# A change to a kernel

A Trainium2 kernel in Tile for eight cores. Each change is traced through the code before it is run; then its result is given, and at the end why.

## The inputs

From the reference program:

~~~python
kernel_name = 'mk_adaln_d1_jaxref_r8_f36996'
_drawn_inputs = setup_float32
def setup_float32(seed: int=0):
    np.random.seed(seed)
    _w = jnp.asarray
    def _L0_attn_setup():
        import jax, jax.numpy as jnp
        import numpy as np
        NH = 16
        key = jax.random.key(0)
        ks = jax.random.split(key, 5)
        B, T, D = (2, 256, 256)
        scale = 0.02
        return {'x': jax.random.normal(ks[0], (B, T, D), dtype=jnp.float32), 'Wq': jax.random.normal(ks[1], (D, D), dtype=jnp.float32) * scale, 'Wk': jax.random.normal(ks[2], (D, D), dtype=jnp.float32) * scale, 'Wv': jax.random.normal(ks[3], (D, D), dtype=jnp.float32) * scale, 'Wo': jax.random.normal(ks[4], (D, D), dtype=jnp.float32) * scale}
    _L0_attn_in = _L0_attn_setup()
    def _L0_ffn_setup():
        import jax, jax.numpy as jnp
        import numpy as np
        TOP_K = 2
        key = jax.random.key(0)
        ks = jax.random.split(key, 5)
        B, S, D, F, E = (2, 128, 256, 512, 8)
        scale_in = 1.0 / np.sqrt(D)
        scale_f = 1.0 / np.sqrt(F)
        return {'hidden_states': jax.random.normal(ks[0], (B, S, D), dtype=jnp.float32), 'gate_w': jax.random.normal(ks[1], (D, E), dtype=jnp.float32) * scale_in, 'w1': jax.random.normal(ks[2], (E, D, F), dtype=jnp.float32) * scale_in, 'w3': jax.random.normal(ks[3], (E, D, F), dtype=jnp.float32) * scale_in, 'w2': jax.random.normal(ks[4], (E, F, D), dtype=jnp.float32) * scale_f}
    _L0_ffn_in = _L0_ffn_setup()
    _L0_c = _w((lambda *s: np.random.randn(*s).astype(np.float32) * 0.05)(4, 256))
    _L0_wmod = _w((lambda *s: np.random.randn(*s).astype(np.float32) * 0.05)(256, 6 * 256) * 256 ** (-0.5))
    _d = {'L0_attn_x': _L0_attn_in['x'], 'L0_attn_Wq': _L0_attn_in['Wq'], 'L0_attn_Wk': _L0_attn_in['Wk'], 'L0_attn_Wv': _L0_attn_in['Wv'], 'L0_attn_Wo': _L0_attn_in['Wo'], 'L0_ffn_gate_w': _L0_ffn_in['gate_w'], 'L0_ffn_w1': _L0_ffn_in['w1'], 'L0_ffn_w3': _L0_ffn_in['w3'], 'L0_ffn_w2': _L0_ffn_in['w2'], 'L0_c': _L0_c, 'L0_wmod': _L0_wmod}
    _x0 = _d['L0_attn_x']
    _d['L0_attn_x'] = jax.random.normal(jax.random.fold_in(jax.random.key(0), 1), (4, 512, 256), dtype=_x0.dtype)
    del _x0
    return _d
def setup_float32(seed=0):
    import zlib
    import numpy as np
    out = dict(_drawn_inputs(seed))
    spreads = {}
    factors = {'L0_attn_Wq': 8.0, 'L0_attn_Wk': 8.0, 'L0_attn_Wv': 8.0, 'L0_attn_Wo': 8.0}
    for name, (base, spread) in spreads.items():
        noise = np.random.default_rng([zlib.crc32(name.encode()), seed]).standard_normal(out[name].shape)
        drawn = base * np.exp(spread * noise) if base else spread * noise
        out[name] = jnp.asarray(drawn.astype(out[name].dtype))
    for name, factor in factors.items():
        out[name] = (out[name] * factor).astype(out[name].dtype)
    return out
def setup_inputs():
    return {k: jnp.asarray(v).astype(jnp.bfloat16) for k, v in setup_float32(0).items()}
~~~

## The kernel

This version passes the check below.

~~~python
import numpy as np
import ml_dtypes
import concourse.bass as bass
from concourse import mybir
F32 = mybir.dt.float32
BF16 = mybir.dt.bfloat16
ACT = mybir.ActivationFunctionType
ALU = mybir.AluOpType
AX = mybir.AxisListType
NE = 8
def input_shard_spec():
    return {
        "L0_attn_x": (("core_a", "core_b"), None, None),
        "L0_c": (("core_a", "core_b"), None),
    }
def kernel(tc, ins, outs):
    nc = tc.nc
    x, c = ins["L0_attn_x"], ins["L0_c"]
    wq, wk, wv, wo = (ins["L0_attn_W" + n] for n in "qkvo")
    gw, w1, w3, w2 = (ins["L0_ffn_" + n] for n in ("gate_w", "w1", "w3", "w2"))
    wmod = ins["L0_wmod"]
    out = outs[0]
    p = np.arange(128)
    k32 = np.arange(32)
    cb = np.zeros((128, 456), np.float32)
    cb[:, 0:128] = np.eye(128)
    cb[:, 128:136] = np.arange(8)[None, :]
    cb[:, 136:264] = (p[:, None] < p[None, :])
    cb[:, 264:328] = np.arange(1, 65)[None, :]
    cbt = nc.inline_tensor(cb.astype(ml_dtypes.bfloat16), name="const_bf")
    ce = np.zeros((32, 11, 128), np.float32)
    for g in range(4):
        ce[:, g, :] = (p[None, :] == 32 * g + k32[:, None])
        ce[g, 4, :] = (p // 32 == g)
        ce[g, 5, :] = np.where(p >= 32 * (g + 1), -30000.0, 0.0)
    ce[:, 6, 0:32] = np.where(k32[None, :] > k32[:, None], -30000.0, 0.0)
    ce[:, 6, 32:64] = np.where(k32[None, :] < k32[:, None], -30000.0, 0.0)
    for par in range(2):
        ce[par, 7 + par, :] = -1.0
        ce[par, 9 + par, :] = -1.0
        for g in range(1, 4):
            ce[2 + g, 9 + par, :] = (p // 32 == g)
    cet = nc.inline_tensor(np.tile(ce.reshape(32, 11 * 128), (4, 1)).astype(ml_dtypes.bfloat16), name="const_mask")
    cf = np.zeros((2, 128, 6), np.float32)
    even = ((p // 16) % 2 == 0).astype(np.float32)
    for h in range(2):
        cf[h, :, 0] = 0.25 * even
        cf[h, :, 1] = 0.25 * (1 - even)
        cf[h, :, 2] = h
        cf[h, :, 3] = 1 - h
        cf[h, :, 4] = -30000.0 * (1 - h)
        cf[h, :, 5] = -30000.0 * h
    cft = nc.inline_tensor(cf.reshape(256, 6), name="const_f")
    pid = nc.sync.partition_id()
    h = nc.sync.snap(pid % 2)
    with (
        tc.sbuf_pool(name="sb", bufs=1) as sb,
        tc.sbuf_pool(name="wk", bufs=3) as wkp,
        tc.psum_pool(name="psA", bufs=6) as psA,
        tc.psum_pool(name="psB", bufs=2) as psB,
    ):
        def pa(dt=F32, n=512):
            return psA.tile([128, n], dt, name="pa", tag="a")
        def pb(shape, dt=F32):
            return psB.tile(shape, dt, name="pb", tag="b")
        dz = sb.tile([128, 512], BF16, name="dz")
        nc.vector.memset(dz[:], 0.0)
        def keep_warm(n, cols=512):
            t = pb([128, 512])
            for _ in range(n):
                nc.tensor.matmul(t[:, 0:cols], lhsT=dz[:, 0:128], rhs=dz[:, 0:cols], start=True, stop=True)
        xb = sb.tile([128, 4, 256], BF16, name="xb")
        cbs = sb.tile([128, 456], BF16, name="cbs")
        ces = sb.tile([128, 11, 128], BF16, name="ces")
        cfs = sb.tile([128, 6], F32, name="cfs")
        wn = sb.tile([128, 4, 2, 256], BF16, name="wn")
        cT = sb.tile([128, 2], BF16, name="cT")
        wm = sb.tile([128, 2, 1536], BF16, name="wm")
        gws = sb.tile([128, 2, 8], BF16, name="gws")
        xr = x[0]
        offs = [h * 128, (1 - h) * 128, (3 - h) * 128, (2 - 2 * h) * 128]
        for i in range(4):
            nc.sync.dma_start(out=xb[:, i, :], in_=xr[bass.ds(offs[i], 128), :])
        wmr = wmod.rearrange("(k p) n -> p k n", p=128)
        nc.scalar.dma_start(out=cT[:], in_=c[0, :].rearrange("(k p) -> p k", p=128))
        nc.scalar.dma_start(out=wn[:, 1], in_=wk.rearrange("(k p) i -> p k i", p=128))
        nc.scalar.dma_start(out=wn[:, 0], in_=wq.rearrange("(k p) i -> p k i", p=128))
        nc.gpsimd.dma_start(out=cbs[:], in_=cbt[:, :])
        nc.scalar.dma_start(out=wm[:, :, 0:512], in_=wmr[:, :, 0:512])
        nc.sync.dma_start(out=cfs[:], in_=cft[bass.ds(h * 128, 128), :])
        nc.sync.dma_start(out=ces[:].rearrange("p a b -> p (a b)"), in_=cet[:, :])
        nc.sync.dma_start(out=wn[:, 2], in_=wv.rearrange("(k p) i -> p k i", p=128))
        nc.gpsimd.dma_start(out=gws[:], in_=gw.rearrange("(k p) e -> p k e", p=128))
        nc.sync.dma_start(out=wm[:, :, 512:1536], in_=wmr[:, :, 512:1536])
        nc.sync.dma_start(out=wn[:, 3], in_=wo.rearrange("(k p) i -> p k i", p=128))
        w1s, w3s, w2s = [], [], []
        for e in range(NE):
            a = sb.tile([128, 2, 512], BF16, name=f"w1_{e}")
            b = sb.tile([128, 2, 512], BF16, name=f"w3_{e}")
            d = sb.tile([128, 4, 256], BF16, name=f"w2_{e}")
            nc.sync.dma_start(out=a[:], in_=w1[e].rearrange("(k p) f -> p k f", p=128))
            nc.sync.dma_start(out=b[:], in_=w3[e].rearrange("(k p) f -> p k f", p=128))
            nc.sync.dma_start(out=d[:], in_=w2[e].rearrange("(k p) f -> p k f", p=128))
            w1s.append(a); w3s.append(b); w2s.append(d)
        ident = cbs[:, 0:128]
        iota8 = cbs[:, 128:136]
        before = cbs[:, 136:264]
        iota64 = cbs[:, 264:328]
        order = tc.manual_schedule(engines={mybir.EngineType.PE})
        order.__enter__()
        keep_warm(11)
        warm = sb.tile([128, 1], F32, name="warm")
        nc.gpsimd.memset(warm[:], 0.0)
        nc.scalar.activation(warm[:], warm[:], ACT.Tanh)
        th = sb.tile([128, 2], F32, name="th")
        sc = sb.tile([128, 2], BF16, name="sc")
        nc.scalar.activation(th[:], cT[:], ACT.Tanh, scale=0.5)
        nc.vector.tensor_scalar(th[:], th[:], 0.5, 0.5, ALU.mult, ALU.add)
        nc.vector.tensor_tensor(sc[:], th[:], cT[:], ALU.mult)
        modp = pb([128, 12])
        mod = sb.tile([128, 12], F32, name="mod")
        def mod_cols(js):
            for j in js:
                for k in range(2):
                    nc.tensor.matmul(modp[:, j:j + 1], lhsT=wm[:, k, j * 128:(j + 1) * 128],
                                     rhs=sc[:, k:k + 1], start=(k == 0), stop=(k == 1))
        wT = sb.tile([128, 4, 2, 256], BF16, name="wT")
        def wtrans(w, src):
            t = pb([128, 2, 256], BF16)
            for k in range(2):
                for oc in range(2):
                    nc.tensor.transpose(t[:, k, oc * 128:(oc + 1) * 128],
                                        src[:, oc, k * 128:(k + 1) * 128], ident)
            nc.scalar.copy(wT[:, w], t[:])
        st = sb.tile([128, 4, 6], F32, name="st")
        mv = sb.tile([128, 4, 2], F32, name="mv")
        rs = sb.tile([128, 4], F32, name="rs")
        mhalf = sb.tile([128, 4], F32, name="mhalf")
        nc.gpsimd.memset(mhalf[:], -0.5)
        xn = sb.tile([128, 4, 256], BF16, name="xn")
        hT = sb.tile([128, 2, 512], BF16, name="hT")
        def rstd(dst, var, n):
            t = wkp.tile([128, n], F32, name="rt", tag=f"rt{n}")
            nc.vector.tensor_scalar(t[:], var, 1e-5, None, ALU.add)
            nc.gpsimd.tensor_tensor(dst, t[:], mhalf[:, 0:n], ALU.pow)
        for i in range(4):
            nc.vector.bn_stats(st[:, i, :], xb[:, i, :])
            nc.vector.bn_aggr(mv[:, i, :], st[:, i, :])
        for w in (1, 0):
            wtrans(w, wn[:, w])
        keep_warm(2)
        mod_cols(range(4))
        nc.vector.tensor_copy(mod[:, 0:2], modp[:, 0:2])
        nc.vector.tensor_scalar(mod[:, 2:4], modp[:, 2:4], 1.0, None, ALU.add)
        keep_warm(2)
        wtrans(2, wn[:, 2])
        rstd(rs[:], mv[:, :, 1], 4)
        nmr = sb.tile([128, 4], F32, name="nmr")
        nc.vector.scalar_tensor_tensor(nmr[:], mv[:, :, 0], -1.0, rs[:], ALU.mult, ALU.mult)
        tps = [pa(BF16, 512) for _ in range(2)]
        for i in range(4):
            if i % 2 == 0:
                nc.vector.tensor_scalar(xn[:, i, :], xb[:, i, :], mv[:, i, 0:1], rs[:, i:i + 1],
                                        ALU.subtract, ALU.mult)
            else:
                nc.scalar.activation(xn[:, i, :], xb[:, i, :], ACT.Identity, scale=rs[:, i:i + 1],
                                     bias=nmr[:, i:i + 1])
            for k in range(2):
                nc.tensor.transpose(tps[k][:, i * 128:(i + 1) * 128], xn[:, i, k * 128:(k + 1) * 128], ident)
        keep_warm(1)
        nc.vector.tensor_scalar(hT[:, 0, :], tps[0][:], mod[:, 2:3], mod[:, 0:1], ALU.mult, ALU.add)
        nc.scalar.activation(hT[:, 1, :], tps[1][:], ACT.Identity, scale=mod[:, 3:4], bias=mod[:, 1:2])
        KT = sb.tile([128, 2, 512], BF16, name="KT")
        Qm = sb.tile([128, 2, 2, 3, 128], BF16, name="Qm")
        Va = sb.tile([128, 4, 16, 17], BF16, name="Va")
        Vx = sb.tile([128, 2, 272], BF16, name="Vx")
        nc.gpsimd.memset(Va[:], 1.0)
        mt = sb.tile([128, 2, 3, 4, 32], BF16, name="mt")
        mT = sb.tile([128, 2, 3, 128], BF16, name="mT")
        nc.gpsimd.memset(mt[:], 0.0)
        for g in range(1, 4):
            nc.gpsimd.memset(mt[0:32 * g, :, :, :, 2 + g], -30000.0)
        def qkproj(cc):
            kp = pa()
            qp = pa()[:, 0:256].rearrange("p (s t) -> p s t", s=2)
            for k in range(2):
                nc.tensor.matmul(qp, lhsT=wT[:, 0, k, cc * 128:(cc + 1) * 128],
                                 rhs=hT[:, k, :].rearrange("p (a b t) -> p a b t", a=2, b=2)[:, :, 0],
                                 start=(k == 0), stop=(k == 1))
            nc.vector.tensor_scalar(Qm[:, 0, cc, 0:2, :], qp, cfs[:, 0:1], None, ALU.mult)
            nc.scalar.activation(Qm[:, 1, cc, 0:2, :], qp, ACT.Copy, scale=cfs[:, 1:2])
            for k in range(2):
                nc.tensor.matmul(kp[:], lhsT=wT[:, 1, k, cc * 128:(cc + 1) * 128], rhs=hT[:, k, :],
                                 start=(k == 0), stop=(k == 1))
            nc.scalar.copy(KT[:, cc], kp[:])
            Qc = Qm[:, :, cc]
            nc.gpsimd.tensor_scalar(Qc[:, :, 2], Qc[:, :, 0], cfs[:, 2:3], None, ALU.mult)
            nc.vector.scalar_tensor_tensor(Qc[:, :, 2], Qc[:, :, 1], cfs[:, 3:4], Qc[:, :, 2], ALU.mult, ALU.add)
        def vproj():
            for b2 in range(2):
                vp = pa().rearrange("p (b o) -> p b o", b=2)
                for i in range(2):
                    for k in range(2):
                        t0 = (2 * b2 + i) * 128
                        nc.tensor.matmul(vp[:, i, :], lhsT=hT[:, k, t0:t0 + 128], rhs=wT[:, 2, k, :],
                                         start=(k == 0), stop=(k == 1), skip_group_check=True)
                nc.scalar.copy(Va[:, 2 * b2:2 * b2 + 2, :, 0:16], vp.rearrange("p b (h d) -> p b h d", h=16))
            for sl in range(2):
                nc.gpsimd.tensor_scalar(Vx[:, sl, :], Va[:, 3].rearrange("p h d -> p (h d)"),
                                        cfs[:, 2 + sl:3 + sl], None, ALU.mult)
        def clamp(dst, src, shape, nm):
            m = sb.tile(shape, F32, name=nm + "m")
            s = sb.tile(shape, F32, name=nm + "s")
            nc.vector.tensor_scalar(m[:], src, -0.25, -1.0, ALU.min, ALU.mult)
            nc.vector.scalar_tensor_tensor(m[:], src, 0.25, m[:], ALU.max, ALU.max)
            nc.gpsimd.tensor_scalar(s[:], src, 0.0, 2.0, ALU.is_ge, ALU.mult)
            nc.gpsimd.tensor_scalar(s[:], s[:], -1.0, None, ALU.add)
            nc.gpsimd.tensor_tensor(dst, s[:], m[:], ALU.mult)
        ga = sb.tile([128, 2], F32, name="ga")
        gb = sb.tile([128, 256], F32, name="gb")
        wog = sb.tile([128, 2, 256], BF16, name="wog")
        scb = sb.tile([128, 2, 128], BF16, name="scb")
        def mod_rest():
            modp2 = pb([128, 12])
            for j in range(4, 10):
                for k in range(2):
                    nc.tensor.matmul(modp2[:, j:j + 1], lhsT=wm[:, k, j * 128:(j + 1) * 128],
                                     rhs=sc[:, k:k + 1], start=(k == 0), stop=(k == 1))
            mr = sb.tile([128, 6], F32, name="mr")
            nc.scalar.copy(mr[:], modp2[:, 4:10])
            nc.gpsimd.tensor_copy(mod[:, 6:8], mr[:, 2:4])
            nc.gpsimd.tensor_scalar(mod[:, 8:10], mr[:, 4:6], 1.0, None, ALU.add)
            clamp(ga[:], mr[:, 0:2], [128, 2], "ga")
            for oc in range(2):
                nc.gpsimd.tensor_scalar(wog[:, oc, :], wn[:, 3, oc, :], ga[:, oc:oc + 1], None, ALU.mult)
            wtrans(3, wog[:])
            nc.gpsimd.tensor_copy(scb[:], sc[:].unsqueeze(2).to_broadcast([128, 2, 128]))
            gbp = pb([128, 256])
            for k in range(2):
                nc.tensor.matmul(gbp[:], lhsT=scb[:, k, :], rhs=wm[:, k, 1280:1536], start=(k == 0), stop=(k == 1))
            gbs = sb.tile([128, 256], F32, name="gbraw")
            nc.scalar.copy(gbs[:], gbp[:])
            clamp(gb[:], gbs[:], [128, 256], "gb")
        mpa = sb.tile([128, 2, 4, 2], F32, name="mpa")
        mpd = sb.tile([128, 2, 4, 2, 2], F32, name="mpd")
        mpx = sb.tile([128, 2, 4, 2], F32, name="mpx")
        def kblk(r0, cc, kb, n=1):
            return KT[r0:r0 + 32, cc, kb * 128:(kb + n) * 128]
        def mmt(r0, o, l, r, st, sp):
            return lambda: nc.tensor.matmul(o, lhsT=l, rhs=r, start=st, stop=sp, tile_position=(r0, 0),
                                            skip_group_check=True)
        def p1(kind, cc, rp):
            mm = []
            rgs = (2 * rp, 2 * rp + 1)
            bk = {rg: pa() for rg in rgs}
            def score(rg, par, c0, c1, slot, kb, st, sp):
                r0 = 32 * rg
                mm.append(mmt(r0, bk[rg][:, c0:c1], Qm[r0:r0 + 32, par, cc, slot, :],
                              KT[r0:r0 + 32, cc, kb * 128:kb * 128 + c1 - c0], st, sp))
            if kind == "a":
                for par in range(2):
                    for rg in rgs:
                        score(rg, par, par * 256, par * 256 + 256, 1, 0, par == 0, True)
            elif kind == "x":
                for par in range(2):
                    for rg in rgs:
                        score(rg, par, par * 128, par * 128 + 128, 2, 3, par == 0, True)
            else:
                for rg in rgs:
                    r0 = 32 * rg
                    mm.append(mmt(r0, bk[rg][:].rearrange("p (c t) -> p c t", c=4), ces[r0:r0 + 32, 4, :],
                                  ces[r0:r0 + 32, 5, :].unsqueeze(1).to_broadcast([32, 4, 128]), True, False))
                for g in range(4):
                    for rg in rgs:
                        r0 = 32 * rg
                        o = bk[rg][:].rearrange("p (c t) -> p c t", c=4)[:, :, 32 * g:32 * g + 32]
                        mm.append(mmt(r0, o, ces[r0:r0 + 32, g, :],
                                      ces[r0:r0 + 32, 6, 0:32].unsqueeze(1).to_broadcast([32, 4, 32]), False, False))
                for sl in range(2):
                    for par in range(2):
                        for rg in rgs:
                            c0 = (sl * 2 + par) * 128
                            score(rg, par, c0, c0 + 128, sl, 2 * sl, False, True)
            def fin():
                for rg in rgs:
                    if kind == "a":
                        d, n, q = mpa[:, cc, rg], 512, 2
                    elif kind == "x":
                        d, n, q = mpx[:, cc, rg], 256, 2
                    else:
                        d, n, q = mpd[:, cc, rg].rearrange("p a b -> p (a b)"), 512, 4
                    nc.vector.tensor_reduce(d, bk[rg][:, 0:n].rearrange("p (q s) -> p q s", q=q), AX.X, ALU.max)
            return mm, fin
        Ps = {}
        def p2(kind, cc, rp):
            mm = []
            rgs = (2 * rp, 2 * rp + 1)
            bk = {rg: pa() for rg in rgs}
            nb = 1 if kind == "x" else 2
            for b2 in range(nb):
                for rg in rgs:
                    r0 = 32 * rg
                    kb, sl = {"a": (b2, 1), "x": (3, 2), "d": (2 * b2, b2)}[kind]
                    mm.append(mmt(r0, bk[rg][:, b2 * 256:b2 * 256 + 256], KT[r0:r0 + 32, cc, kb * 128:kb * 128 + 128],
                                  Qm[r0:r0 + 32, :, cc, sl, :], b2 == 0, False))
            if kind == "d":
                for g in range(4):
                    for rg in rgs:
                        r0 = 32 * rg
                        o = bk[rg][:].rearrange("p (c t) -> p c t", c=4)[:, :, 32 * g:32 * g + 32]
                        mm.append(mmt(r0, o, ces[r0:r0 + 32, g, :],
                                      ces[r0:r0 + 32, 6, 32:64].unsqueeze(1).to_broadcast([32, 4, 32]), False, False))
            for par in range(2):
                for rg in rgs:
                    r0 = 32 * rg
                    o = bk[rg][:, 0:nb * 256].rearrange("p (a b t) -> p a b t", a=nb, b=2)[:, :, par]
                    if kind == "d":
                        l, r = ces[r0:r0 + 32, 9 + par, :], mT[r0:r0 + 32, cc, 0:2, :]
                    elif kind == "a":
                        l, r = ces[r0:r0 + 32, 7 + par, :], mT[r0:r0 + 32, cc, 1, :].unsqueeze(1).to_broadcast([32, 2, 128])
                    else:
                        l, r = ces[r0:r0 + 32, 7 + par, :], mT[r0:r0 + 32, cc, 2:3, :]
                    mm.append(mmt(r0, o, l, r, False, True))
            def fin():
                for rg in rgs:
                    P = wkp.tile([128, nb * 256], BF16, name="P" + kind, tag="P" + kind, bufs=8)
                    nc.scalar.activation(P[:], bk[rg][:, 0:nb * 256], ACT.Exp)
                    Ps[kind, cc, rg] = P
            return mm, fin
        def run(*units):
            n = max(len(u[0]) for u in units)
            for i in range(n):
                for u in units:
                    for m in u[0][i * len(u[0]) // n:(i + 1) * len(u[0]) // n]:
                        m()
            for u in units:
                u[1]()
        def combine(cc):
            mm = wkp.tile([128, 3, 4, 2], F32, name="mm", tag="mm")
            f = lambda t: t.rearrange("p a b -> p (a b)")
            nc.vector.tensor_tensor(mm[:, 2], mpd[:, cc, :, 1, :], mpa[:, cc], ALU.max)
            nc.vector.scalar_tensor_tensor(mm[:, 0], mpx[:, cc], cfs[:, 4:5], mpd[:, cc, :, 0, :], ALU.add, ALU.max)
            nc.vector.scalar_tensor_tensor(f(mm[:, 1]), f(mpx[:, cc]), cfs[:, 5:6], f(mm[:, 2]), ALU.add, ALU.max)
            nc.vector.tensor_scalar(f(mm[:, 2]), f(mm[:, 0]), cfs[:, 2:3], None, ALU.mult)
            nc.vector.scalar_tensor_tensor(f(mm[:, 2]), f(mm[:, 1]), cfs[:, 3:4], f(mm[:, 2]), ALU.mult, ALU.add)
            nc.vector.tensor_copy(mt[:, cc, :, :, 0:2], mm[:])
            yield
            t = pb([128, 3, 128], BF16)
            for sl in range(3):
                nc.tensor.transpose(t[:, sl], mt[:, cc, sl].rearrange("p g x -> p (g x)"), ident)
            nc.scalar.copy(mT[:, cc], t[:])
        Os = {}
        def pv(kind, cc, col, sl, V, first, last):
            for rg in range(4):
                for par in range(2):
                    hd = cc * 8 + rg * 2 + par
                    o = sl * 136 + (rg * 2 + par) * 17
                    n0 = (col * 2 + par) * 128
                    nc.tensor.matmul(Os[cc][:, o:o + 17], lhsT=Ps[kind, cc, rg][:, n0:n0 + 128],
                                     rhs=V[:, hd * 17:(hd + 1) * 17], start=first and rg == 0 and par == 0,
                                     stop=last, skip_group_check=True)
        zz = sb.tile([128, 2, 256], BF16, name="zz")
        def norm(cc):
            den = wkp.tile([128, 16], F32, name="den", tag="den")
            Ov = Os[cc][:].rearrange("p (s h d) -> p s h d", s=2, h=8)
            dv = den[:].rearrange("p (s h) -> p s h", s=2)
            nc.vector.reciprocal(dv, Ov[:, :, :, 16])
            for sl in range(2):
                nc.vector.tensor_tensor(zz[:, sl, cc * 128:(cc + 1) * 128].rearrange("p (h d) -> p h d", h=8),
                                        Ov[:, sl, :, 0:16], dv[:, sl].unsqueeze(2).to_broadcast([128, 8, 16]), ALU.mult)
        Vf = [Va[:, i].rearrange("p h d -> p (h d)") for i in range(4)]
        x2 = sb.tile([128, 2, 256], F32, name="x2")
        mine = sb.tile([128, 2, 256], BF16, name="mine")
        def chain(s):
            z = zz[:, s]
            zT = wkp.tile([128, 2, 128], BF16, name="zT", tag="zT")
            t = pb([128, 2, 128], BF16)
            for k in range(2):
                nc.tensor.transpose(t[:, k, :], z[:, k * 128:(k + 1) * 128], ident)
            nc.vector.tensor_copy(zT[:], t[:])
            yield
            ap = pb([128, 256])
            for k in range(2):
                nc.tensor.matmul(ap[:], lhsT=zT[:, k, :], rhs=wT[:, 3, k, :], start=(k == 0), stop=(k == 1))
            nc.vector.tensor_tensor(x2[:, s, :], ap[:], xb[:, 2 * s, :], ALU.add)
            st2 = wkp.tile([128, 6], F32, name="st2", tag="st2")
            mv2 = wkp.tile([128, 2], F32, name="mv2", tag="mv2")
            rs2 = wkp.tile([128, 1], F32, name="rs2", tag="rs2")
            xn2 = wkp.tile([128, 256], BF16, name="xn2", tag="xn2")
            h2 = wkp.tile([128, 2, 128], BF16, name="h2", tag="h2")
            nc.vector.bn_stats(st2[:], x2[:, s, :])
            nc.vector.bn_aggr(mv2[:], st2[:])
            rstd(rs2[:], mv2[:, 1:2], 1)
            nc.vector.tensor_scalar(xn2[:], x2[:, s, :], mv2[:, 0:1], rs2[:], ALU.subtract, ALU.mult)
            yield
            t = pb([128, 2, 128], BF16)
            for k in range(2):
                nc.tensor.transpose(t[:, k, :], xn2[:, k * 128:(k + 1) * 128], ident)
            for k in range(2):
                nc.vector.tensor_scalar(h2[:, k, :], t[:, k, :], mod[:, 8 + k:9 + k], mod[:, 6 + k:7 + k],
                                        ALU.mult, ALU.add)
            yield
            lp = pb([128, 8])
            for k in range(2):
                nc.tensor.matmul(lp[:], lhsT=h2[:, k, :], rhs=gws[:, k, :], start=(k == 0), stop=(k == 1))
            lg = wkp.tile([128, 8], F32, name="lg", tag="lg")
            m8 = wkp.tile([128, 8], F32, name="m8", tag="m8")
            i8 = wkp.tile([128, 8], mybir.dt.uint32, name="i8", tag="i8")
            i8f = wkp.tile([128, 8], F32, name="i8f", tag="i8f")
            ex = wkp.tile([128, 8], F32, name="ex", tag="ex")
            dn = wkp.tile([128, 8], F32, name="dn", tag="dn")
            sm = wkp.tile([128, 1], F32, name="sm", tag="sm")
            nm = wkp.tile([128, 1], F32, name="nm", tag="nm")
            oh = wkp.tile([128, 2, 8], BF16, name="oh", tag="oh")
            sel = wkp.tile([128, 8], BF16, name="sel", tag="sel")
            posm = wkp.tile([128, 8], BF16, name="posm", tag="posm")
            cmb = wkp.tile([128, 8], BF16, name="cmb", tag="cmb")
            G = wkp.tile([128, 8, 64], BF16, name="G", tag="G", bufs=2)
            GW = wkp.tile([128, 8, 64], BF16, name="GW", tag="GW", bufs=2)
            nc.vector.tensor_copy(lg[:], lp[:])
            nc.vector.max(m8[:], lg[:])
            nc.vector.max_index(i8[:], m8[:], lg[:])
            nc.vector.tensor_copy(i8f[:], i8[:])
            for j in range(2):
                nc.vector.tensor_scalar(oh[:, j], iota8, i8f[:, j:j + 1], None, ALU.is_equal)
            nc.vector.tensor_tensor(sel[:], oh[:, 0], oh[:, 1], ALU.add)
            yield
            pp = pb([128, 8])
            nc.tensor.matmul(pp[:], lhsT=before, rhs=sel[:], start=True, stop=True)
            nc.vector.scalar_tensor_tensor(posm[:], pp[:], 1.0, sel[:], ALU.add, ALU.mult)
            nc.vector.tensor_tensor(G[:], iota64.unsqueeze(1).to_broadcast([128, 8, 64]),
                                    posm[:].unsqueeze(2).to_broadcast([128, 8, 64]), ALU.is_equal)
            nc.vector.tensor_scalar(nm[:], m8[:, 0:1], -0.5, None, ALU.mult)
            nc.scalar.activation(ex[:], m8[:], ACT.Tanh, bias=nm[:], scale=0.5)
            nc.vector.tensor_scalar(dn[:], ex[:], -1.0, 1.0, ALU.mult, ALU.add)
            nc.vector.reciprocal(dn[:], dn[:])
            nc.vector.scalar_tensor_tensor(ex[:], ex[:], 1.0, dn[:], ALU.add, ALU.mult)
            nc.vector.tensor_reduce(sm[:], ex[:], AX.X, ALU.add)
            nc.vector.reciprocal(sm[:], sm[:])
            nc.vector.tensor_scalar(ex[:, 0:2], ex[:, 0:2], sm[:], None, ALU.mult)
            nc.vector.tensor_scalar(cmb[:], oh[:, 0], ex[:, 0:1], None, ALU.mult)
            nc.vector.scalar_tensor_tensor(cmb[:], oh[:, 1], ex[:, 1:2], cmb[:], ALU.mult, ALU.add)
            nc.gpsimd.tensor_tensor(GW[:], G[:], cmb[:].unsqueeze(2).to_broadcast([128, 8, 64]), ALU.mult)
            yield
            X = wkp.tile([128, 2, 512], BF16, name="X", tag="X", bufs=2)
            Gf = G[:].rearrange("p e c -> p (e c)")
            GWf = GW[:].rearrange("p e c -> p (e c)")
            GT = wkp.tile([128, 4, 128], BF16, name="GT", tag="GT", bufs=2)
            xg = [pa() for _ in range(2)]
            for k in range(2):
                nc.tensor.matmul(xg[k][:], lhsT=xn2[:, k * 128:(k + 1) * 128], rhs=Gf, start=True, stop=True)
            nc.vector.tensor_scalar(X[:, 0], xg[0][:], mod[:, 8:9], mod[:, 6:7], ALU.mult, ALU.add)
            nc.scalar.activation(X[:, 1], xg[1][:], ACT.Identity, scale=mod[:, 9:10], bias=mod[:, 7:8])
            XG[s] = (X, GT)
            yield
            gt = pb([128, 4, 128], BF16)
            for pr in range(4):
                nc.tensor.transpose(gt[:, pr], GWf[:, pr * 128:(pr + 1) * 128], ident)
            nc.vector.tensor_copy(GT[:], gt[:])
        XG = {}
        def ffn(s):
            X, GT = XG[s]
            hids = []
            ys = []
            def down(pr):
                yp = pa(n=256)
                for f in range(4):
                    for i in range(2):
                        nc.tensor.matmul(yp[64 * i:64 * i + 64, :], lhsT=hids[pr][:, i, f, :],
                                         rhs=w2s[2 * pr + i][:, f, :], start=(f == 0), stop=(f == 3),
                                         tile_position=(0, 64 * i), skip_group_check=True)
                y = wkp.tile([128, 256], BF16, name="y", tag="y", bufs=8)
                nc.vector.tensor_tensor(y[:], yp[:], gb[:], ALU.mult)
                ys.append(y)
            def up(e):
                pr, i = divmod(e, 2)
                if i == 0:
                    hids.append(wkp.tile([128, 2, 4, 64], BF16, name="hid", tag="hid", bufs=8))
                hid = hids[pr]
                gu = pa().rearrange("p (w f c) -> p w f c", w=2, f=4)
                for w, ws in ((0, w1s[e]), (1, w3s[e])):
                    for f in range(4):
                        for k in range(2):
                            nc.tensor.matmul(gu[:, w, f], lhsT=ws[:, k, f * 128:(f + 1) * 128],
                                             rhs=X[:, k, e * 64:(e + 1) * 64], start=(k == 0), stop=(k == 1),
                                             skip_group_check=True)
                sg = wkp.tile([128, 4, 64], BF16, name="sg", tag="sg", bufs=8)
                nc.scalar.activation(sg[:], gu[:, 0], ACT.Silu)
                nc.vector.tensor_tensor(hid[:, i], gu[:, 1], sg[:], ALU.mult)
            def scatter():
                acc = pb([128, 256])
                for pr in range(4):
                    nc.tensor.matmul(acc[:], lhsT=GT[:, pr], rhs=ys[pr][:], start=(pr == 0), stop=(pr == 3))
                nc.vector.tensor_tensor(mine[:, s, :], acc[:], x2[:, s, :], ALU.add)
            return up, down, scatter
        qkproj(0)
        keep_warm(1)
        run(p1("a", 0, 0), p1("a", 0, 1))
        qkproj(1)
        run(p1("d", 0, 0), p1("d", 0, 1))
        vproj()
        run(p1("x", 0, 0), p1("x", 0, 1))
        c0 = combine(0)
        next(c0)
        run(p1("a", 1, 0), p1("a", 1, 1))
        next(c0, None)
        keep_warm(1)
        run(p1("d", 1, 0), p2("a", 0, 1))
        run(p1("d", 1, 1), p2("a", 0, 0))
        keep_warm(1)
        run(p1("x", 1, 0), p2("d", 0, 1))
        Os[0] = pb([128, 272])
        run(p1("x", 1, 1), p2("d", 0, 0))
        c1 = combine(1)
        next(c1)
        pv("a", 0, 0, 1, Vf[0], True, False)
        pv("a", 0, 1, 1, Vf[1], False, False)
        run(p2("x", 0, 0), p2("x", 0, 1))
        next(c1, None)
        pv("d", 0, 0, 0, Vf[0], False, False)
        pv("d", 0, 1, 1, Vf[2], False, False)
        run(p2("a", 1, 0), p2("a", 1, 1))
        pv("x", 0, 0, 0, Vx[:, 0, :], False, True)
        pv("x", 0, 0, 1, Vx[:, 1, :], False, True)
        norm(0)
        run(p2("d", 1, 0), p2("d", 1, 1))
        mod_rest()
        Os[1] = pb([128, 272])
        pv("a", 1, 0, 1, Vf[0], True, False)
        pv("a", 1, 1, 1, Vf[1], False, False)
        run(p2("x", 1, 0), p2("x", 1, 1))
        pv("d", 1, 0, 0, Vf[0], False, False)
        pv("d", 1, 1, 1, Vf[2], False, False)
        pv("x", 1, 0, 0, Vx[:, 0, :], False, True)
        pv("x", 1, 0, 1, Vx[:, 1, :], False, True)
        norm(1)
        h0, h1 = chain(0), chain(1)
        keep_warm(2)
        next(h0)
        next(h1)
        keep_warm(1)
        next(h0)
        next(h1)
        keep_warm(5)
        next(h0)
        keep_warm(2)
        next(h0)
        next(h1)
        keep_warm(4)
        next(h0)
        next(h1)
        keep_warm(3)
        next(h0)
        next(h1)
        keep_warm(2)
        next(h0, None)
        f0 = ffn(0)
        up, down, scat = f0
        up(0)
        next(h1)
        up(1)
        up(2)
        up(3)
        next(h1, None)
        down(0)
        up(4)
        up(5)
        down(1)
        up(6)
        up(7)
        down(2)
        up1, down1, scat1 = ffn(1)
        up1(0)
        up1(1)
        down(3)
        up1(2)
        scat()
        up1(3)
        down1(0)
        up1(4)
        up1(5)
        down1(1)
        up1(6)
        up1(7)
        down1(2)
        keep_warm(1)
        down1(3)
        scat1()
        order.__exit__(None, None, None)
        every = sb.tile([128, 8, 512], BF16, name="every")
        with tc.collective(replica_groups=[list(range(8))], shared_outs=[every[:]], sems=1) as cc:
            (recv,) = cc.sems
            cc.remote_dma_broadcast_einops(every[:], mine[:].rearrange("p s d -> p (s d)"), remote_sem=recv,
                                           repeat="R p f -> S p R f")
            cc.wait_inc(recv, 16, acquire=[every[:]])
        ev = every[:].rearrange("p (b h) (s d) -> p b h s d", h=2, s=2)
        for hh in range(2):
            for s in range(2):
                r0 = hh * 128 if s == 0 else (3 - hh) * 128
                nc.sync.dma_start(out=out[:, r0:r0 + 128, :].rearrange("b p d -> p b d"), in_=ev[:, :, hh, s, :])
~~~

## The check

Each version is built for the chip and then run in the instruction-level simulator with its race detector on. The run must end, and the outputs must be finite and agree with the reference within bounds. A version can fail by a data race, a semaphore race, a deadlock, NaN or inf, wrong values, a read of memory that it has not written, or a refusal by the build. The simulator fills memory that was never written with NaN and refuses most reads of bytes that still belong to an earlier tile. Tile gives a tile its slot at its first write; tiles of one tag take their slots in the order in which the code first writes them, while other ready work may be reordered; a deadlock over slots is found when the kernel is built.

## Change 1, to the kernel above

~~~diff
--- before.py
+++ after.py
@@ -51,8 +51,8 @@
         cf[h, :, 4] = -30000.0 * (1 - h)
         cf[h, :, 5] = -30000.0 * h
     cft = nc.inline_tensor(cf.reshape(256, 6), name="const_f")
-    pid = nc.sync.partition_id()
-    h = nc.sync.snap(pid % 2)
+    h = nc.sync.snap(nc.sync.partition_id() % 2)
+    ha = nc.scalar.snap(nc.scalar.partition_id() % 2)
     with (
         tc.sbuf_pool(name="sb", bufs=1) as sb,
         tc.sbuf_pool(name="wk", bufs=3) as wkp,
@@ -78,18 +78,19 @@
         wm = sb.tile([128, 2, 1536], BF16, name="wm")
         gws = sb.tile([128, 2, 8], BF16, name="gws")
         xr = x[0]
-        offs = [h * 128, (1 - h) * 128, (3 - h) * 128, (2 - 2 * h) * 128]
-        for i in range(4):
-            nc.sync.dma_start(out=xb[:, i, :], in_=xr[bass.ds(offs[i], 128), :])
         wmr = wmod.rearrange("(k p) n -> p k n", p=128)
+        nc.gpsimd.dma_start(out=cbs[:], in_=cbt[:, :])
+        nc.sync.dma_start(out=xb[:, 0, :], in_=xr[bass.ds(h * 128, 128), :])
+        nc.scalar.dma_start(out=xb[:, 1, :], in_=xr[bass.ds((1 - ha) * 128, 128), :])
+        nc.sync.dma_start(out=xb[:, 2, :], in_=xr[bass.ds((3 - h) * 128, 128), :])
+        nc.scalar.dma_start(out=xb[:, 3, :], in_=xr[bass.ds((2 - 2 * ha) * 128, 128), :])
+        nc.sync.dma_start(out=wn[:, 1], in_=wk.rearrange("(k p) i -> p k i", p=128))
         nc.scalar.dma_start(out=cT[:], in_=c[0, :].rearrange("(k p) -> p k", p=128))
-        nc.scalar.dma_start(out=wn[:, 1], in_=wk.rearrange("(k p) i -> p k i", p=128))
-        nc.scalar.dma_start(out=wn[:, 0], in_=wq.rearrange("(k p) i -> p k i", p=128))
-        nc.gpsimd.dma_start(out=cbs[:], in_=cbt[:, :])
+        nc.sync.dma_start(out=wn[:, 0], in_=wq.rearrange("(k p) i -> p k i", p=128))
         nc.scalar.dma_start(out=wm[:, :, 0:512], in_=wmr[:, :, 0:512])
         nc.sync.dma_start(out=cfs[:], in_=cft[bass.ds(h * 128, 128), :])
+        nc.sync.dma_start(out=wn[:, 2], in_=wv.rearrange("(k p) i -> p k i", p=128))
         nc.sync.dma_start(out=ces[:].rearrange("p a b -> p (a b)"), in_=cet[:, :])
-        nc.sync.dma_start(out=wn[:, 2], in_=wv.rearrange("(k p) i -> p k i", p=128))
         nc.gpsimd.dma_start(out=gws[:], in_=gw.rearrange("(k p) e -> p k e", p=128))
         nc.sync.dma_start(out=wm[:, :, 512:1536], in_=wmr[:, :, 512:1536])
         nc.sync.dma_start(out=wn[:, 3], in_=wo.rearrange("(k p) i -> p k i", p=128))
@@ -106,7 +107,7 @@
         iota8 = cbs[:, 128:136]
         before = cbs[:, 136:264]
         iota64 = cbs[:, 264:328]
-        order = tc.manual_schedule(engines={mybir.EngineType.PE})
+        order = tc.manual_schedule(engines={mybir.EngineType.PE, mybir.EngineType.DVE, mybir.EngineType.Activation})
         order.__enter__()
         keep_warm(11)
         warm = sb.tile([128, 1], F32, name="warm")
@@ -114,24 +115,24 @@
         nc.scalar.activation(warm[:], warm[:], ACT.Tanh)
         th = sb.tile([128, 2], F32, name="th")
         sc = sb.tile([128, 2], BF16, name="sc")
-        nc.scalar.activation(th[:], cT[:], ACT.Tanh, scale=0.5)
-        nc.vector.tensor_scalar(th[:], th[:], 0.5, 0.5, ALU.mult, ALU.add)
-        nc.vector.tensor_tensor(sc[:], th[:], cT[:], ALU.mult)
-        modp = pb([128, 12])
         mod = sb.tile([128, 12], F32, name="mod")
         def mod_cols(js):
+            modp = pb([128, 12])
             for j in js:
                 for k in range(2):
                     nc.tensor.matmul(modp[:, j:j + 1], lhsT=wm[:, k, j * 128:(j + 1) * 128],
                                      rhs=sc[:, k:k + 1], start=(k == 0), stop=(k == 1))
+            return modp
         wT = sb.tile([128, 4, 2, 256], BF16, name="wT")
-        def wtrans(w, src):
+        def wtrans_pe(w, src):
             t = pb([128, 2, 256], BF16)
             for k in range(2):
                 for oc in range(2):
                     nc.tensor.transpose(t[:, k, oc * 128:(oc + 1) * 128],
                                         src[:, oc, k * 128:(k + 1) * 128], ident)
-            nc.scalar.copy(wT[:, w], t[:])
+            return t
+        def wtrans(w, src):
+            nc.scalar.copy(wT[:, w], wtrans_pe(w, src)[:])
         st = sb.tile([128, 4, 6], F32, name="st")
         mv = sb.tile([128, 4, 2], F32, name="mv")
         rs = sb.tile([128, 4], F32, name="rs")
@@ -143,18 +144,25 @@
             t = wkp.tile([128, n], F32, name="rt", tag=f"rt{n}")
             nc.vector.tensor_scalar(t[:], var, 1e-5, None, ALU.add)
             nc.gpsimd.tensor_tensor(dst, t[:], mhalf[:, 0:n], ALU.pow)
-        for i in range(4):
+        def stats(i):
             nc.vector.bn_stats(st[:, i, :], xb[:, i, :])
             nc.vector.bn_aggr(mv[:, i, :], st[:, i, :])
-        for w in (1, 0):
-            wtrans(w, wn[:, w])
-        keep_warm(2)
-        mod_cols(range(4))
+        stats(0)
+        stats(1)
+        stats(2)
+        stats(3)
+        rstd(rs[:], mv[:, :, 1], 4)
+        wtrans(1, wn[:, 1])
+        nc.scalar.activation(th[:], cT[:], ACT.Tanh, scale=0.5)
+        nc.vector.tensor_scalar(th[:], th[:], 0.5, 0.5, ALU.mult, ALU.add)
+        nc.vector.tensor_tensor(sc[:], th[:], cT[:], ALU.mult)
+        keep_warm(1)
+        wtrans(0, wn[:, 0])
+        keep_warm(1)
+        modp = mod_cols(range(4))
         nc.vector.tensor_copy(mod[:, 0:2], modp[:, 0:2])
         nc.vector.tensor_scalar(mod[:, 2:4], modp[:, 2:4], 1.0, None, ALU.add)
         keep_warm(2)
-        wtrans(2, wn[:, 2])
-        rstd(rs[:], mv[:, :, 1], 4)
         nmr = sb.tile([128, 4], F32, name="nmr")
         nc.vector.scalar_tensor_tensor(nmr[:], mv[:, :, 0], -1.0, rs[:], ALU.mult, ALU.mult)
         tps = [pa(BF16, 512) for _ in range(2)]
@@ -167,15 +175,22 @@
                                      bias=nmr[:, i:i + 1])
             for k in range(2):
                 nc.tensor.transpose(tps[k][:, i * 128:(i + 1) * 128], xn[:, i, k * 128:(k + 1) * 128], ident)
-        keep_warm(1)
+        wtrans_v = wtrans_pe(2, wn[:, 2])
         nc.vector.tensor_scalar(hT[:, 0, :], tps[0][:], mod[:, 2:3], mod[:, 0:1], ALU.mult, ALU.add)
         nc.scalar.activation(hT[:, 1, :], tps[1][:], ACT.Identity, scale=mod[:, 3:4], bias=mod[:, 1:2])
+        nc.scalar.copy(wT[:, 2], wtrans_v[:])
+        hx = sb.tile([128, 2, 128], BF16, name="hx")
+        nc.vector.tensor_scalar(hx[:], hT[:, :, 0:128], cfs[:, 2:3], None, ALU.mult)
+        nc.vector.scalar_tensor_tensor(hx[:], hT[:, :, 256:384], cfs[:, 3:4], hx[:], ALU.mult, ALU.add)
+        ih = sb.tile([128, 2, 128], BF16, name="ih")
+        for i in range(2):
+            nc.gpsimd.tensor_scalar(ih[:, i], ident, cfs[:, 2 + i:3 + i], None, ALU.mult)
         KT = sb.tile([128, 2, 512], BF16, name="KT")
         Qm = sb.tile([128, 2, 2, 3, 128], BF16, name="Qm")
         Va = sb.tile([128, 4, 16, 17], BF16, name="Va")
         Vx = sb.tile([128, 2, 272], BF16, name="Vx")
         nc.gpsimd.memset(Va[:], 1.0)
-        mt = sb.tile([128, 2, 3, 4, 32], BF16, name="mt")
+        mt = sb.tile([128, 2, 2, 4, 32], BF16, name="mt")
         mT = sb.tile([128, 2, 3, 128], BF16, name="mT")
         nc.gpsimd.memset(mt[:], 0.0)
         for g in range(1, 4):
@@ -193,9 +208,14 @@
                 nc.tensor.matmul(kp[:], lhsT=wT[:, 1, k, cc * 128:(cc + 1) * 128], rhs=hT[:, k, :],
                                  start=(k == 0), stop=(k == 1))
             nc.scalar.copy(KT[:, cc], kp[:])
-            Qc = Qm[:, :, cc]
-            nc.gpsimd.tensor_scalar(Qc[:, :, 2], Qc[:, :, 0], cfs[:, 2:3], None, ALU.mult)
-            nc.vector.scalar_tensor_tensor(Qc[:, :, 2], Qc[:, :, 1], cfs[:, 3:4], Qc[:, :, 2], ALU.mult, ALU.add)
+        def qxproj():
+            qx = pb([128, 2, 128])
+            for cc in range(2):
+                for k in range(2):
+                    nc.tensor.matmul(qx[:, cc], lhsT=wT[:, 0, k, cc * 128:(cc + 1) * 128], rhs=hx[:, k, :],
+                                     start=(k == 0), stop=(k == 1), skip_group_check=True)
+            nc.vector.tensor_scalar(Qm[:, 0, :, 2, :], qx[:], cfs[:, 0:1], None, ALU.mult)
+            nc.scalar.activation(Qm[:, 1, :, 2, :], qx[:], ACT.Copy, scale=cfs[:, 1:2])
         def vproj():
             for b2 in range(2):
                 vp = pa().rearrange("p (b o) -> p b o", b=2)
@@ -211,8 +231,9 @@
         def clamp(dst, src, shape, nm):
             m = sb.tile(shape, F32, name=nm + "m")
             s = sb.tile(shape, F32, name=nm + "s")
-            nc.vector.tensor_scalar(m[:], src, -0.25, -1.0, ALU.min, ALU.mult)
-            nc.vector.scalar_tensor_tensor(m[:], src, 0.25, m[:], ALU.max, ALU.max)
+            nc.gpsimd.tensor_scalar(m[:], src, -0.25, -1.0, ALU.min, ALU.mult)
+            nc.gpsimd.tensor_scalar(s[:], src, 0.25, None, ALU.max)
+            nc.gpsimd.tensor_tensor(m[:], m[:], s[:], ALU.max)
             nc.gpsimd.tensor_scalar(s[:], src, 0.0, 2.0, ALU.is_ge, ALU.mult)
             nc.gpsimd.tensor_scalar(s[:], s[:], -1.0, None, ALU.add)
             nc.gpsimd.tensor_tensor(dst, s[:], m[:], ALU.mult)
@@ -220,27 +241,26 @@
         gb = sb.tile([128, 256], F32, name="gb")
         wog = sb.tile([128, 2, 256], BF16, name="wog")
         scb = sb.tile([128, 2, 128], BF16, name="scb")
+        nc.gpsimd.tensor_copy(scb[:], sc[:].unsqueeze(2).to_broadcast([128, 2, 128]))
         def mod_rest():
-            modp2 = pb([128, 12])
+            modp2 = pb([128, 512])
             for j in range(4, 10):
                 for k in range(2):
                     nc.tensor.matmul(modp2[:, j:j + 1], lhsT=wm[:, k, j * 128:(j + 1) * 128],
-                                     rhs=sc[:, k:k + 1], start=(k == 0), stop=(k == 1))
+                                     rhs=sc[:, k:k + 1], start=(k == 0), stop=(k == 1), skip_group_check=True)
+            for k in range(2):
+                nc.tensor.matmul(modp2[:, 256:512], lhsT=scb[:, k, :], rhs=wm[:, k, 1280:1536],
+                                 start=(k == 0), stop=(k == 1), skip_group_check=True)
             mr = sb.tile([128, 6], F32, name="mr")
             nc.scalar.copy(mr[:], modp2[:, 4:10])
+            gbraw = sb.tile([128, 256], F32, name="gbraw")
+            nc.scalar.copy(gbraw[:], modp2[:, 256:512])
             nc.gpsimd.tensor_copy(mod[:, 6:8], mr[:, 2:4])
             nc.gpsimd.tensor_scalar(mod[:, 8:10], mr[:, 4:6], 1.0, None, ALU.add)
             clamp(ga[:], mr[:, 0:2], [128, 2], "ga")
             for oc in range(2):
                 nc.gpsimd.tensor_scalar(wog[:, oc, :], wn[:, 3, oc, :], ga[:, oc:oc + 1], None, ALU.mult)
-            wtrans(3, wog[:])
-            nc.gpsimd.tensor_copy(scb[:], sc[:].unsqueeze(2).to_broadcast([128, 2, 128]))
-            gbp = pb([128, 256])
-            for k in range(2):
-                nc.tensor.matmul(gbp[:], lhsT=scb[:, k, :], rhs=wm[:, k, 1280:1536], start=(k == 0), stop=(k == 1))
-            gbs = sb.tile([128, 256], F32, name="gbraw")
-            nc.scalar.copy(gbs[:], gbp[:])
-            clamp(gb[:], gbs[:], [128, 256], "gb")
+            clamp(gb[:], gbraw[:], [128, 256], "gb")
         mpa = sb.tile([128, 2, 4, 2], F32, name="mpa")
         mpd = sb.tile([128, 2, 4, 2, 2], F32, name="mpd")
         mpx = sb.tile([128, 2, 4, 2], F32, name="mpx")
@@ -336,18 +356,16 @@
             for u in units:
                 u[1]()
         def combine(cc):
-            mm = wkp.tile([128, 3, 4, 2], F32, name="mm", tag="mm")
-            f = lambda t: t.rearrange("p a b -> p (a b)")
-            nc.vector.tensor_tensor(mm[:, 2], mpd[:, cc, :, 1, :], mpa[:, cc], ALU.max)
-            nc.vector.scalar_tensor_tensor(mm[:, 0], mpx[:, cc], cfs[:, 4:5], mpd[:, cc, :, 0, :], ALU.add, ALU.max)
-            nc.vector.scalar_tensor_tensor(f(mm[:, 1]), f(mpx[:, cc]), cfs[:, 5:6], f(mm[:, 2]), ALU.add, ALU.max)
-            nc.vector.tensor_scalar(f(mm[:, 2]), f(mm[:, 0]), cfs[:, 2:3], None, ALU.mult)
-            nc.vector.scalar_tensor_tensor(f(mm[:, 2]), f(mm[:, 1]), cfs[:, 3:4], f(mm[:, 2]), ALU.mult, ALU.add)
-            nc.vector.tensor_copy(mt[:, cc, :, :, 0:2], mm[:])
-            yield
-            t = pb([128, 3, 128], BF16)
-            for sl in range(3):
-                nc.tensor.transpose(t[:, sl], mt[:, cc, sl].rearrange("p g x -> p (g x)"), ident)
+            mm = wkp.tile([128, 4, 2], F32, name="mm", tag="mm")
+            nc.vector.tensor_tensor(mm[:], mpd[:, cc, :, 1, :], mpa[:, cc], ALU.max)
+            nc.vector.scalar_tensor_tensor(mt[:, cc, 0, :, 0:2], mpx[:, cc], cfs[:, 4:5], mpd[:, cc, :, 0, :],
+                                           ALU.add, ALU.max)
+            nc.vector.scalar_tensor_tensor(mt[:, cc, 1, :, 0:2], mpx[:, cc], cfs[:, 5:6], mm[:], ALU.add, ALU.max)
+        def mtrans(cc):
+            t = pb([128, 3, 128])
+            m = [mt[:, cc, sl].rearrange("p g x -> p (g x)") for sl in range(2)]
+            for o, l, r, st_ in ((0, 0, ident, True), (1, 1, ident, False), (2, 0, ih[:, 0], False), (2, 1, ih[:, 1], False)):
+                nc.tensor.matmul(t[:, o], lhsT=m[l], rhs=r, start=st_, stop=True, skip_group_check=True)
             nc.scalar.copy(mT[:, cc], t[:])
         Os = {}
         def pv(kind, cc, col, sl, V, first, last):
@@ -494,29 +512,31 @@
                 nc.vector.tensor_tensor(mine[:, s, :], acc[:], x2[:, s, :], ALU.add)
             return up, down, scatter
         qkproj(0)
+        qkproj(1)
         keep_warm(1)
         run(p1("a", 0, 0), p1("a", 0, 1))
-        qkproj(1)
+        qxproj()
         run(p1("d", 0, 0), p1("d", 0, 1))
         vproj()
         run(p1("x", 0, 0), p1("x", 0, 1))
-        c0 = combine(0)
-        next(c0)
+        combine(0)
+        keep_warm(2)
+        mod_rest()
         run(p1("a", 1, 0), p1("a", 1, 1))
-        next(c0, None)
-        keep_warm(1)
+        mtrans(0)
         run(p1("d", 1, 0), p2("a", 0, 1))
         run(p1("d", 1, 1), p2("a", 0, 0))
         keep_warm(1)
         run(p1("x", 1, 0), p2("d", 0, 1))
+        run(p1("x", 1, 1), p2("d", 0, 0))
+        combine(1)
+        wtrans_o = wtrans_pe(3, wog[:])
         Os[0] = pb([128, 272])
-        run(p1("x", 1, 1), p2("d", 0, 0))
-        c1 = combine(1)
-        next(c1)
         pv("a", 0, 0, 1, Vf[0], True, False)
         pv("a", 0, 1, 1, Vf[1], False, False)
         run(p2("x", 0, 0), p2("x", 0, 1))
-        next(c1, None)
+        nc.scalar.copy(wT[:, 3], wtrans_o[:])
+        mtrans(1)
         pv("d", 0, 0, 0, Vf[0], False, False)
         pv("d", 0, 1, 1, Vf[2], False, False)
         run(p2("a", 1, 0), p2("a", 1, 1))
@@ -524,7 +544,6 @@
         pv("x", 0, 0, 1, Vx[:, 1, :], False, True)
         norm(0)
         run(p2("d", 1, 0), p2("d", 1, 1))
-        mod_rest()
         Os[1] = pb([128, 272])
         pv("a", 1, 0, 1, Vf[0], True, False)
         pv("a", 1, 1, 1, Vf[1], False, False)
@@ -534,6 +553,16 @@
         pv("x", 1, 0, 0, Vx[:, 0, :], False, True)
         pv("x", 1, 0, 1, Vx[:, 1, :], False, True)
         norm(1)
+        def store(s):
+            every = sb.tile([128, 8, 256], BF16, name=f"every{s}")
+            with tc.collective(replica_groups=[list(range(8))], shared_outs=[every[:]], sems=1) as cc:
+                (recv,) = cc.sems
+                cc.remote_dma_broadcast_einops(every[:], mine[:, s], remote_sem=recv, repeat="R p f -> S p R f")
+                cc.wait_inc(recv, 16, acquire=[every[:]])
+            ev = every[:].rearrange("p (b h) d -> p b h d", h=2)
+            for hh in range(2):
+                r0 = hh * 128 if s == 0 else (3 - hh) * 128
+                nc.sync.dma_start(out=out[:, r0:r0 + 128, :].rearrange("b p d -> p b d"), in_=ev[:, :, hh, :])
         h0, h1 = chain(0), chain(1)
         keep_warm(2)
         next(h0)
@@ -575,6 +604,7 @@
         down(3)
         up1(2)
         scat()
+        store(0)
         up1(3)
         down1(0)
         up1(4)
@@ -587,14 +617,4 @@
         down1(3)
         scat1()
         order.__exit__(None, None, None)
-        every = sb.tile([128, 8, 512], BF16, name="every")
-        with tc.collective(replica_groups=[list(range(8))], shared_outs=[every[:]], sems=1) as cc:
-            (recv,) = cc.sems
-            cc.remote_dma_broadcast_einops(every[:], mine[:].rearrange("p s d -> p (s d)"), remote_sem=recv,
-                                           repeat="R p f -> S p R f")
-            cc.wait_inc(recv, 16, acquire=[every[:]])
-        ev = every[:].rearrange("p (b h) (s d) -> p b h s d", h=2, s=2)
-        for hh in range(2):
-            for s in range(2):
-                r0 = hh * 128 if s == 0 else (3 - hh) * 128
-                nc.sync.dma_start(out=out[:, r0:r0 + 128, :].rearrange("b p d -> p b d"), in_=ev[:, :, hh, s, :])
+        store(1)
~~~

### Trace

1. Hunks in order.
 - `h` snapped on sync, new `ha` snapped on scalar.
 - The four `xb` loads split between sync and scalar; wk, wq, wv, consts reordered.
 - Manual order now covers PE, DVE and Activation.
 - `modp` is allocated inside `mod_cols`; `wtrans` is split into `wtrans_pe` plus a copy.
 - Stats, rstd, the tanh of cT and the transposes are reordered.
 - The V transpose goes to a held psB tile `wtrans_v`; new `hx`, `ih`; `mt` shrinks to 2 slots.
 - `qxproj` replaces the slot-2 blend of Q.
 - `clamp` is all gpsimd; `scb` is built early; `mod_rest` uses one 512-column psB tile.
 - `combine` writes `mt` directly; `mtrans` makes three blocks with four matmuls.
 - The main sequence is reordered, with a held `wtrans_o`.
 - `store(s)` makes two collectives, the first inside the manual order.

2. Loads. The old offsets were `h*128, (1-h)*128, (3-h)*128, (2-2h)*128`. The new ones are the same for i = 0..3, with `ha` on scalar for i = 1 and 3. For h=0 they are 0, 128, 384, 256; for h=1 they are 128, 0, 256, 0. The value `ha` is used only by scalar DMAs and `h` only by sync DMAs, so no register crosses engines. Every constant still has a load: `cbs`, `cfs`, `ces`, `gws`, `cT`, `wm` (both parts) and `wn[:,0..3]`.

3. Can the fixed order of ACT and DVE close a cycle at the start? ACT: warm tanh, copy of wT[1], tanh of cT, copy of wT[0]. DVE: four stats, the add of rstd, two ops on th/sc, then the mod copies. PE: keep_warm, transposes for w=1, keep_warm, w=0, keep_warm, mod columns. The mod matmuls need `sc`, which needs DVE after `th`, which needs ACT after the wT[1] copy, which needs only earlier PE work. psB has two slots, and each tile's reader precedes anything that waits on a later tile. `nmr` waits for gpsimd's pow, whose input is the DVE add issued earlier. All edges point backward in program order.

4. The held `wtrans_v`. It takes one psB slot after the `tps` transposes. DVE and ACT then read `tps`, and `nc.scalar.copy(wT[:, 2], wtrans_v[:])` frees the slot. No psB tile is requested in between; the next is the keep_warm after the two `qkproj` calls. `vproj` reads wT[2] after that copy.

5. Is slot 2 of Q the same value? `qp` takes blocks 0 and 2 of hT (`a=2, b=2`, index 0), so slot 0 is columns 0:128 and slot 1 is 256:384. Old slot 2 = h·slot0 + (1-h)·slot1. New `hx` = h·hT[0:128] + (1-h)·hT[256:384], then projected. With h in {0,1} this is an exact selection, so the projection and its rounding agree. `Qm[:, 0, :, 2, :]` is [128, 2, 128], like `qx`. In `qx`, cc=1's start clears the bank's bits after cc=0's group is complete; per the Trainium skill's page "PSUM — Partial Sum Buffer" that clears bits, not data, so cc=0 survives. `qxproj` runs before `p1("x", 0, ..)`, the first reader of slot 2.

6. `combine` and `mt`. `mt[:, cc, 0, :, 0:2]`, `mpx[:, cc]` and `mpd[:, cc, :, 0, :]` are all [128,4,2]. Old mm[1] was max(mpx + cfs5, max(mpd1, mpa)); the new line with `mm[:]` is the same. Rounding to bf16 moved from the copy to the op's output. The memset fills columns 2+g with -30000 on partitions 0:32g for both slots.

7. Does `mtrans` keep three correct blocks in one bank? The tile is 3·128·4 = 1536 B, one bank. Matmul 1 (o=0) has start=True: the bank's bits on all four quadrants clear, then columns 0:128 are set. Matmul 2 (o=1), no start: bits clear, so it overwrites. Matmul 3 (o=2, `ih[:,0]`): overwrites with h·m0ᵀ. Matmul 4 (o=2, `ih[:,1]`): bits set, adds (1-h)·m1ᵀ. The sum is the selected block; the -30000 entries appear in both m0 and m1 and weigh 1 together. All products are finite, so no 0·inf. `ih` is written by gpsimd from `ident` and `cfs` before it is read.

8. `mod_rest`. The tile `modp2` is 512·4 = 2048 B, one full bank. Columns 4 to 9 are written as groups of two, each closed before the next start; then 256:512. Each start clears bits of finished groups only. Reads are `4:10` and `256:512`; columns 0:4 and 10:256 are never read. `scb` is written from `sc` by gpsimd beforehand. The gpsimd clamp computes max(-min(src,-.25), max(src,.25)) into m, then s = ±1: the same function as before. Its sources `mr` and `gbraw` lie in SBUF, so the rule that GpSimd has no PSUM access is kept. The names gam, gas, gbm, gbs and gbraw are distinct.

9. Can the held psB tiles starve PE in the middle? `wtrans_o` takes one slot, `Os[0]` the other. Next come pv "a" (writes Os[0]), `p2("x",0,..)` in psA, the wT[3] copy on ACT, then `mtrans(1)`, which needs a slot. PE waits there for ACT: four Exps and the copy, all of whose PE inputs were issued earlier. It then proceeds. `Os[0]` is freed by `norm(0)`, before `Os[1]` is wanted. `wog` comes from gpsimd work after the early `mod_rest`, which depends on nothing later.

10. psA: each `run` takes four of six slots. For a first run tiles 1-4, next run 5-6 then 7-8 reuse those freed by the previous run's `fin` ops, which stand earlier in DVE or ACT order. In the mixed run `p1("d",1,0)` with `p2("a",0,1)` the same holds. `mtrans(0)` precedes the first p2 with cc=0, `mtrans(1)` precedes p2 "a" with cc=1. `combine(1)` follows both `p1("x",1,..)`. Exp outputs: Pa, Pd, Px each number 8, with `bufs=8`.

11. Tail order on DVE and ACT. Each chain step and each `up`/`down` frees its PSUM tile within itself. `next(h1)` after `up(0)` needs xn2 and G from earlier steps. Every DVE or ACT instruction there waits on earlier text only.

12. `store(0)`. It reads `mine[:, 0]`, written by `scat()` just before; `scat1` later writes `mine[:, 1]`, other bytes. Is the exchange consistent across cores? All run one program, so both collectives come in the same order, each with its own tile (`every0`, `every1`) and its own `cc.sems` request. `wait_inc(recv, 16, acquire=...)` precedes the output DMAs. With R = 2b+h, s=0 goes to rows hh·128 and s=1 to (3-hh)·128, matching the load offsets; together all 512 rows are written once. Whether the two contexts draw one physical semaphore, and how a collective sits inside the manual order, is not in the printed lines; nothing printed makes PE, DVE or ACT wait on it.

13. Space: `hx` and `ih` add 1 KiB, two `every` tiles equal the old one (8192 B), `mt` shrinks by 512 B.

14. Weighing. The riskiest new access is the block-2 accumulation in `mtrans`, closed by the flag tuple `(0, 0, ident, True)` being alone in starting the bank. The second risk is the slot pressure of `wtrans_o` with `Os[0]`, closed by the copy placed before `mtrans(1)`. What remains is the builder's handling of a collective inside the manual order. The forecast is that the version passes.

Verdict before the run: it passes the check (chance of passing: 77 in 100).

### Result

The version was refused by the build.

~~~text
AssertionError: tensor_tensor on nc.gpsimd: max with in0 dt.float32, in1 dt.float32 and out dt.float32 has no Pool-engine datapath: with a floating-point out the Pool engine runs only pow, or add, subtract and mult on floating-point inputs (neuron-cc: NCC_IBIR766 "the Pool engine only supports pow/add/subtract/mult for float TensorTensor", or NCC_IXCG966 / NCC_IXCG083 when in0 is a 32- or 64-bit integer); use nc.vector.tensor_tensor
~~~

## Trying a fix

The message says that a float `tensor_tensor` on `nc.gpsimd` has no datapath for max: with a float output it runs only pow, add, subtract and mult. Its operands are all float32. The line is the change's `nc.gpsimd.tensor_tensor(m[:], m[:], s[:], ALU.max)` in `clamp`, where `m` and `s` are F32; the old code took this max on the vector engine. The other printed gpsimd `tensor_tensor` calls use pow or mult, so no other line repeats the slip. A repair has to join the halves with an allowed operation. For src >= 0, `m` is 0.25 and `s` is max(src, 0.25); for src < 0, `s` is 0.25. One half is therefore always 0.25, and max(m, s) equals m + (s - 0.25). Taking 0.25 off in the `tensor_scalar` and adding keeps `clamp` wholly on gpsimd, as the change intended, and puts no wait into the fixed vector order.

~~~diff
--- before.py
+++ after.py
@@ -233,6 +233,6 @@
             s = sb.tile(shape, F32, name=nm + "s")
             nc.gpsimd.tensor_scalar(m[:], src, -0.25, -1.0, ALU.min, ALU.mult)
-            nc.gpsimd.tensor_scalar(s[:], src, 0.25, None, ALU.max)
-            nc.gpsimd.tensor_tensor(m[:], m[:], s[:], ALU.max)
+            nc.gpsimd.tensor_scalar(s[:], src, 0.25, -0.25, ALU.max, ALU.add)
+            nc.gpsimd.tensor_tensor(m[:], m[:], s[:], ALU.add)
             nc.gpsimd.tensor_scalar(s[:], src, 0.0, 2.0, ALU.is_ge, ALU.mult)
             nc.gpsimd.tensor_scalar(s[:], s[:], -1.0, None, ALU.add)
~~~

Add is in the message's list for float inputs, and the two `tensor_scalar` calls before the refused one raised nothing. For negative src the sum is exact; for positive src it differs by at most float32 rounding. No tile, slot or instruction is added. The refusal came while `mod_rest` was being traced, so the later code is untested: `mtrans` with its shared bank, the held psB tiles, and `store(0)` inside the manual order may hide a second fault. Passing is still more likely. Chance of passing: 74 in 100.

The patched version passed the check.

The run confirms that `clamp` can stay wholly on gpsimd with an add in place of the max, and that the rest of the change passes with it; the patched version was not run on a chip. The patch cures the fault and undoes no line's purpose. It gives up only float32 rounding for positive `src`. No other printed line needs the same mend.

## Why change 1 failed

The rule that decides the case is Pool's own: with a floating-point output, its `tensor_tensor` runs only pow, or add, subtract and mult on floating-point inputs, so it has no max. The builder states it when it meets the line. Before the change, the Vector engine took this max, in `nc.vector.scalar_tensor_tensor(m[:], src, 0.25, m[:], ALU.max, ALU.max)`, so the rule never applied. The max and min that remain on gpsimd are `tensor_scalar` ops with immediates, and the patched version passed with them.

On a chip. The build refuses this version, so no program exists and nothing reaches a chip.

The trace in hindsight. Step 8 went wrong. It took the gpsimd clamp as legal after two tests: that it computes "the same function as before", and that `mr` and `gbraw` lie in SBUF. It assumed without checking that Pool's `tensor_tensor` accepts every ALU op that Vector accepts. The printed code gave a warning but no proof: the kernel before the change used gpsimd `tensor_tensor` only with `ALU.pow` and `ALU.mult`, and kept the two-tensor max on `nc.vector`. The op itself needed a test against Pool's float op set.

Step 14 ranked the `mtrans` accumulation and the psB slot pressure as the riskiest and left the moved ops out. The build stopped at the clamp, and the patched version leaves `mtrans`, the psB order and the early `store(0)` as they were and passes.

To carry over. When an elementwise op moves from the Vector engine to gpsimd, check the ALU op against Pool's set for that instruction form and dtype, besides the operand's memory: a floating-point Pool `tensor_tensor` takes only pow, add, subtract and mult.
